# A change to a kernel

A Trainium2 kernel in raw Bass. Each change is traced through the code before it is run; then its result is given, and at the end why.

## The inputs

From the reference program:

~~~python
kernel_name = 'mk_gnn_preln_d4_gnn_r64_fdc7d8'
~~~

The reference program's inputs, by name, type and shape:

~~~text
x: float32 [50000, 128]
src: int32 [12500]
dst: int32 [12500]
L0_gnn_Ws_rel: float32 [4, 128, 128]
L0_gnn_bs_rel: float32 [4, 128]
L0_gnn_Ws_root: float32 [4, 128, 128]
L1_gnn_W1: float32 [128, 32]
L1_gnn_b1: float32 [32]
L1_gnn_W2: float32 [32, 32]
L1_gnn_b2: float32 [32]
L1_gnn_W3: float32 [32, 32]
L1_gnn_b3: float32 [32]
L1_gnn_Wlin: float32 [32, 128]
L1_gnn_blin: float32 [128]
L2_gnn_Wm1: float32 [256, 256]
L2_gnn_bm1: float32 [256]
L2_gnn_Wm2: float32 [256, 256]
L2_gnn_bm2: float32 [256]
L2_gnn_Wm3: float32 [256, 128]
L2_gnn_bm3: float32 [128]
L2_gnn_Wn1: float32 [256, 256]
L2_gnn_bn1: float32 [256]
L2_gnn_Wn2: float32 [256, 128]
L2_gnn_bn2: float32 [128]
~~~

## The kernel

This version passes the check below. Parts that the changes do not touch are left out, as marked.

~~~python
import numpy as np
import concourse.bass as bass
from concourse import mybir
from contextlib import ExitStack
F32 = mybir.dt.float32
I32 = mybir.dt.int32
U8 = mybir.dt.uint8
ALU = mybir.AluOpType
ACT = mybir.ActivationFunctionType
N = 50000
D = 128
E = 12500
HG = 32
LAYERS = 4
HOPS = 10
ALPHA = 0.1
EPS = 1e-5
P = 128
TPC = 4
CH = TPC * P
NCH = -(-E // CH)
NT = NCH * TPC
NE = NCH * CH
# ... lines 24 to 26 left out
class Events:
    def __init__(self, sem, names, chunks, lead=0):
        self.sem, self.names, self.chunks, self.lead = sem, names, chunks, lead
        self.size = len(names) * chunks
    def at(self, i, name, u, before=0):
        return i * self.size + ((self.lead - before) * self.size + self.names.index(name) * self.chunks + u + 1)
# ... lines 33 to 39 left out
    def sem(self, name):
        self.sems.append(self.nc.alloc_semaphore(name))
        return self.sems[-1]
# ... lines 43 to 45 left out
def load_weights(nc, a, sb, pb, sem):
# ... lines 47 to 50 left out
    root, rel = tile("root", [P, LAYERS, D]), tile("rel", [P, LAYERS, D])
    b_rel = tile("b_rel", [P, LAYERS])
    w1, wlin = tile("w1", [P, HG]), tile("wlin", [HG, D])
    w3t = tile("w3t", [HG, TPC, HG])
    bd2, wc = tile("bd2", [P, P]), tile("wc", [P, TPC, D])
    b3 = tile("b3", [HG, 1])
    b1row, b2row, bm3row = tile("b1row", [P, HG]), tile("b2row", [P, HG]), tile("bm3row", [P, D])
    wm1, wm2, wm3 = tile("wm1", [P, 2, 256]), tile("wm2", [P, 2, 256]), tile("wm3", [P, 2, D])
    wn1, wn2 = tile("wn1", [P, 2, 256]), tile("wn2", [P, 2, D])
# ... lines 60 to 65 left out
    power = tile("power", [P, CH // P * 2])
    with Phase(nc) as ctx:
        ps = ctx.enter_context(nc.psum_tensor("ps_setup", [P, 3, 512], F32))
# ... lines 69 to 91 left out
        for t in range(TPC):
            rows = slice(t * HG, (t + 1) * HG)
# ... lines 94 to 111 left out
        def _(pe):
            pe.wait_ge(loaded, 16 * (len(plain) + len(packed)))
            pe.wait_ge(summed, 1)
            pe.matmul(ps[:, 0, 0:D], w3t[:].rearrange("k t i -> k (t i)"), wlin[:], start=True, stop=True)
# ... lines 116 to 120 left out
        def _(dve):
# ... lines 122 to 126 left out
            dve.tensor_scalar(iso_b1[:], raw[:, 0:1], 0.5, None, ALU.mult)
            dve.tensor_scalar(iso_b2[:], raw[:, 1:2], 0.5, None, ALU.mult)
# ... lines 129 to 132 left out
            for t in range(TPC):
                g = slice(t * HG, (t + 1) * HG)
                ins = dve.tensor_copy(wc[g, t, :], ps[g, 0, 0:D])
            ins.then_inc(summed, 1)
            dve.wait_ge(summed, 2)
            dve.scalar_tensor_tensor(out=iso_b2[:], in0=ps[:, 1, 0:1], scalar=0.25, in1=iso_b2[:],
                                     op0=ALU.mult, op1=ALU.add)
            dve.tensor_tensor(bz[:], bz[:], raw[:, 2:3], ALU.add).then_inc(summed, 1)
            dve.wait_ge(summed, 3)
            dve.tensor_scalar(dst_bz[:], bz[:], 0.5, None, ALU.mult).then_inc(summed, 1)
            dve.wait_ge(folded, 2)
            dve.wait_ge(summed, 4)
            dve.scalar_tensor_tensor(out=iso_bz[:], in0=ps[:, 0, 0:1], scalar=0.25, in1=dst_bz[:],
                                     op0=ALU.mult, op1=ALU.add)
    return w
def isolated_rows(nc, a, w, name, chunks, passes, taps=None, slots=None):
    U = chunks
    whole = taps is None
    PE_ = (["t0"] + [f"l{l}" for l in range(LAYERS)] + ["tx1", "t1", "g1", "g2", "g3", "tx2", "t2", "na", "nb", "up"]
           + ["tx3"])
# ... lines 153 to 180 stand in the diff
        NTAP = 10
        if not whole:
            tap = [sb(f"tap{k}", [P, CH]) for k in range(2)]
            idx = [ctx.enter_context(nc.sbuf_tensor(f"{name}_idx{u}", [P, TPC], I32)) for u in range(U)]
            idx_in = sem("idx_in")
            tap_stored = [[sem(f"tap{k}_stored{u}") for u in range(U)] for k in range(2)]
        block = ctx.enter_context(nc.Block())
        last = passes - 1
        def wait(eng, ev, i, what, u):
            eng.wait_ge(ev.sem, ev.at(i, what, u))
        def loop(eng, body):
            if last:
                with eng.Fori(0, last) as i:
                    body(i)
            body(last)
        def row0(i, u):
            if isinstance(i, int) and whole:
                return min((i * U + u) * CH, N - CH)
            return i * (U * CH) + u * CH
        def dram(t, i, u):
            r0 = row0(i, u)
            rows = t[bass.ds(r0, CH), :] if not isinstance(r0, int) else t[r0:r0 + CH, :]
            return rows.rearrange("(p t) f -> p (t f)", t=TPC)
        @block.sync
        def _(sp):
            def body(i):
                if whole:
                    for u in range(U):
                        sp.wait_ge(x_used[u], i + 1)
                        sp.dma_start(xin[u][:], dram(a["x"], i, u)).then_inc(x_in[u], 16)
                    for u in range(U):
                        wait(sp, dve_ev, i, "o", u)
                        if not isinstance(i, int) or u < U - 1:
                            pass
                        else:
                            sp.wait_ge(stored[u - 1], 16 * (i + 2))
                        sp.dma_start(dram(a["out"], i, u), out[u][:]).then_inc(stored[u], 16)
# ... lines 218 to 224 stand in the diff
            for u in range(U):
                sp.sem_inc(stored[u], 16)
                if not whole:
                    for k in range(2):
                        sp.sem_inc(tap_stored[k][u], 16)
            loop(sp, body)
            for u in range(U):
                if whole:
                    sp.wait_ge(stored[u], 16 * passes + 16)
                else:
                    for k in range(2):
                        sp.wait_ge(tap_stored[k][u], 16 * passes * NTAP // 2 + 16)
        @block.gpsimd
        def _(pool):
            if not whole:
                def fetch(i):
                    for u in range(U):
# ... lines 242 to 245 left out
                        pool.sem_inc(held, 1)
                        for t in range(TPC):
                            pool.indirect_dma_start(
                                xin[u][:, t * D:(t + 1) * D], None, a["x"],
                                bass.IndirectOffsetOnAxis(idx[u][:, t:t + 1], 0),
                                bounds_check=bound, oob_is_err=False).then_inc(x_in[u], 16)
            bound = pool.to_reg(N - 1)
            def body(i):
                for k in range(4):
                    if k == 2 and not whole and i is not last:
                        fetch(i + 1)
                    for u in range(U):
                        wait(pool, dve_ev, i, f"ve{k}", u)
                        pool.tensor_tensor(rs[u][:], ve[u][:], w["power"][:, 0:TPC], ALU.pow).then_inc(pool_ev.sem, 1)
            if not whole:
                fetch(0)
            loop(pool, body)
        @block.tensor
        def _(pe):
# ... lines 265 to 271 stand in the diff
                done(ins)
            def back(src, u):
                for t in range(TPC):
                    c = slice(t * P, (t + 1) * P)
                    ins = pe.transpose(ps[u][:, c], src[:, c], w["ident"][:])
                done(ins)
            def body(i):
                us = range(U)
                for u in us:
                    to_features(i, u, 0)
                for l in range(LAYERS):
                    for u in us:
                        if l == 0:
                            wait(pe, act_ev, i, "h0", u)
# ... lines 286 to 292 stand in the diff
                            wait(pe, dve_ev, i, f"h{l}", u)
                            back(hT[u], u)
                for u in us:
                    wait(pe, dve_ev, i, f"h{LAYERS - 1}", u)
                    back(hT[u], u)
                for u in us:
                    to_features(i, u, 1)
                for u in us:
                    wait(pe, act_ev, i, "h1", u)
                    for t in range(TPC):
                        ins = pe.matmul(ps[u][t * HG:(t + 1) * HG, 0:P], w["w1"][:], hT[u][:, t * P:(t + 1) * P],
                                        start=True, stop=True)
                    done(ins)
                if not whole:
                    for u in us:
# ... lines 308 to 321 stand in the diff
                        wait(pe, dve_ev, i, "s2", u)
                        done(pe.transpose(ps[u][:, 0:P], xn[u][:, 0:P], w["ident"][:]))
                for u in us:
# ... lines 325 to 331 stand in the diff
                for u in us:
                    wait(pe, act_ev, i, "tT", u)
                    back(ex[u], u)
                for u in us:
                    to_features(i, u, 2)
                for b, what in ((0, "na"), (1, "nb")):
                    for u in us:
                        wait(pe, act_ev, i, "h2" if b == 0 else "na", u)
                        done(pe.matmul(ps[u][:], w["wn1"][:, 0, b * P:(b + 1) * P], hT[u][:], start=True, stop=True))
                for u in us:
                    wait(pe, act_ev, i, "nb", u)
                    for b in range(2):
                        ins = pe.matmul(ps[u][:], w["wn2"][:, b, :], nT[u][:, b, :], start=b == 0, stop=b == 1)
                    done(ins)
                for u in us:
                    wait(pe, act_ev, i, "uT", u)
                    back(em[u], u)
# ... lines 349 to 384 stand in the diff
            def done(ins):
                ins.then_inc(dve_ev.sem, 1)
            def layernorm(i, k, x, before, used=None):
                us = range(U)
                for u in us:
                    if before == "x_in":
                        dve.wait_ge(x_in[u], (16 if whole else 64) * (i + 1))
                    else:
                        wait(dve, dve_ev, i, before, u)
                    for t in range(TPC):
                        ins = dve.bn_stats(st[u][:, t, :], x[u][:, t * D:(t + 1) * D])
                        if used is not None and t == 0:
                            ins.then_inc(used[u], 1)
                    done(ins)
                wait(dve, dve_ev, i, f"st{k}", U - 1)
                dve.sem_inc(held, 1)
                for u in us:
                    for t in range(TPC):
                        ins = dve.bn_aggr(mv[u][:, t, :], st[u][:, t, :])
# ... lines 404 to 501 stand in the diff
def constants(nc, sb, n):
    c = {}
    HI = NODE_ROWS // P
    c["row_i"] = sb("c_row_i", [P, HI], I32)
    c["row"] = sb("c_row", [P, HI], F32)
    c["part_i"] = sb("c_part_i", [P, 1], I32)
    c["part"] = sb("c_part", [P, 1], F32)
    c["below"] = sb("c_below", [P, P], F32)
    c["above"] = sb("c_above", [P, P], F32)
    c["slot1"] = sb("c_slot1", [P, NT], I32)
    c["pos1"] = sb("c_pos1", [P, P], F32)
    c["pos1_i"] = sb("c_pos1_i", [P, P], I32)
    with Phase(nc) as ctx:
        counted = ctx.sem(f"iota_written{n}")
        cast = ctx.sem(f"iota_cast{n}")
        block = ctx.enter_context(nc.Block())
        @block.gpsimd
        def _(pool):
            pool.iota(c["row_i"][:], [[1, HI]], base=0, channel_multiplier=0)
            pool.iota(c["part_i"][:], [[1, 1]], base=0, channel_multiplier=1)
            pool.iota(c["slot1"][:], [[CH, NCH], [1, TPC]], base=1, channel_multiplier=TPC)
# ... lines 523 to 533 left out
def sort_edges(nc, a, w, c, pairs):
# ... lines 535 to 537 left out
    U = TPC
    with Phase(nc) as ctx:
        sb = lambda n, shape, dt=F32: ctx.enter_context(nc.sbuf_tensor("sort_" + n, shape, dt))
        sem = lambda n: ctx.sem("sort_" + n)
# ... lines 542 to 551 left out
        ring = lambda n, width, dt=F32: [sb(f"{n}{u}", [P, width], dt) for u in range(U)]
        hot_lo, hot_hi, lo_t, table = ring("hot_lo", P, BF), ring("hot_hi", HI, BF), ring("lo_t", P), ring("table", HI)
        same, looked, rank, base = ring("same", P), ring("looked", HI), ring("rank", 1), ring("base", 1)
        to, pair = ring("to", 1, I32), ring("pair", 2, I32)
# ... lines 556 to 562 left out
        hot = Events(sem("hot_made"), ["hot"], U)
        hot_used = [sem(f"hot_used{u}") for u in range(U)]
        copied, looked_up = sem("table_copied"), sem("looked_up")
        walk = Events(sem("dve_walk"), ["hot", "same", "rank", "base", "pair", "place"], U)
# ... lines 567 to 585 left out
        def _(pool):
            bound = pool.to_reg(NE)
            with pool.Fori(0, NCH) as i:
                for u in range(U):
                    pool.wait_ge(walk.sem, walk.at(i, "place", u))
                    pool.sem_inc(held, 1)
                    pool.indirect_dma_start(pairs, bass.IndirectOffsetOnAxis(to[u][:], 0), pair[u][:], None,
# ... lines 593 to 596 left out
        def _(pe):
            for u in range(U):
                pe.sem_inc(hot_used[u], 1)
# ... lines 600 to 603 left out
            pe.wait_ge(hot.sem, hot.at(0, "hot", 0))
            pe.matmul(ps_c[:, 0:HI], zero[:], hot_hi[0][:], start=True, stop=True, skip_group_check=True)
            with pe.Fori(0, NCH) as i:
                for u in range(U):
                    pe.wait_ge(hot.sem, hot.at(i, "hot", u))
# ... lines 609 to 616 left out
            with pe.Fori(0, NCH) as i:
                for u in range(U):
                    pe.wait_ge(walk.sem, walk.at(i, "hot", u))
# ... lines 620 to 624 left out
        def _(act):
            with act.Fori(0, NCH) as i:
                for u in range(U):
                    act.wait_ge(looked_up, i * U + (u + 1))
                    act.activation(table[u][:], ps_c[:, 0:HI], ACT.Identity).then_inc(copied, 1)
        @block.vector
        def _(dve):
# ... lines 632 to 668 left out
            linked(dve.tensor_tensor(upto[:], upto[:], total[:], ALU.subtract))
            dve.tensor_tensor(start[:], upto[:], ps_l[1][:, 0:HI], ALU.add).then_inc(started, 1)
            dve.wait_ge(b_in, 32)
            def tile_walk(i):
                def mine(name, u):
                    dve.wait_ge(walk.sem, walk.at(i, name, u))
                def done(ins):
                    ins.then_inc(walk.sem, 1)
                for u in range(U):
                    e = bass.ds(i * CH + u * P, P)
                    dve.tensor_scalar(lo_t[u][:], lo_b[:, e], c["part"][:], None, ALU.is_equal)
                    done(hot_rows(i, u, i * U + u))
                for u in range(U):
                    e = bass.ds(i * CH + u * P, P)
                    done(dve.tensor_scalar(same[u][:], dst_b[:, e], cols[:, 0, bass.ds(i * U + u, 1)], None,
                                           ALU.is_equal))
                for u in range(U):
                    mine("same", u)
                    done(dve.tensor_tensor_reduce(out=same[u][:], in0=same[u][:], in1=c["below"][:], scale=1.0,
                                                  scalar=1.0, op0=ALU.mult, op1=ALU.add, accum_out=rank[u][:]))
                for u in range(U):
                    dve.wait_ge(looked_up, i * U + (u + 2))
                    done(dve.tensor_tensor_reduce(out=looked[u][:], in0=ps_l[u][:, 0:HI], in1=hot_hi[u][:], scale=1.0,
                                                  scalar=0.0, op0=ALU.mult, op1=ALU.add, accum_out=base[u][:]))
                for u in range(U):
# ... lines 694 to 696 left out
                    done(dve.tensor_copy(pair[u][:, 1:2], src_c[:, bass.ds(i * U + u, 1)]))
                for u in range(U):
                    mine("base", u)
                    done(dve.tensor_tensor(to[u][:], base[u][:], rank[u][:], ALU.add))
# ... lines 701 to 703 left out
def edge_tables(nc, a, w, c, pairs, g, flat, mean_out):
    with Phase(nc) as ctx:
        t_ = lambda n, shape, dt=F32: ctx.enter_context(nc.sbuf_tensor("idx_" + n, shape, dt))
        sem = lambda n: ctx.sem("idx_" + n)
# ... lines 708 to 721 left out
        ps = [ctx.enter_context(nc.psum_tensor(f"idx_ps{k}", [P, 512], F32)) for k in range(6)]
# ... lines 723 to 773 left out
        def _(dve):
# ... lines 775 to 794 left out
            dve.tensor_tensor(f_idx[:], first[:], c["pos1"][0:NT, :], ALU.mult)
            linked(dve.tensor_tensor(l_idx[:], last[:], c["pos1"][0:NT, :], ALU.mult))
            linked(dve.tensor_scalar(far[:], last[:], -BIG, BIG, ALU.mult, ALU.add))
# ... lines 798 to 812 left out
            linked(dve.tensor_tensor(out_r[:, 2, :], l_idx[:], f_idx[:], ALU.subtract))
# ... lines 814 to 816 left out
            linked(dve.tensor_scalar(far[:], last[:], -float(FAR), float(FAR), ALU.mult, ALU.add))
# ... lines 818 to 829 left out
            dve.tensor_tensor(g["root_deg"][:], cols[:, 2, :], g["norm"][:], ALU.mult)
            dve.tensor_tensor(g["f1"][:], cols[:, 2, :], g["dinv"][:], ALU.mult)
            dve.wait_ge(b_in, 16)
            for t in range(NT):
                e = slice(t * P, (t + 1) * P)
                dve.tensor_scalar(mean[:, e], bc[:, e], cols[:, 0, t:t + 1], g["inv_deg"][:, t:t + 1],
                                  ALU.is_equal, ALU.mult)
# ... lines 837 to 841 left out
            linked(dve.tensor_scalar(tmp[:], found_f[:], 0.0, float(FAR), ALU.is_equal, ALU.mult))
# ... lines 843 to 853 left out
STAGES = {
# ... lines 855 to 859 left out
    "D": ["D_st", "D_ag", "D_ve", "D_rs", "D_nm", "D_xn", "D_t", "D_h", "D_na", "D_ra", "D_nb", "D_rb", "D_up", "D_u",
# ... lines 861 to 863 left out
class Track:
    def __init__(self, sem, names, first=0):
        self.sem, self.names, self.first = sem, names, first
    def begin(self, eng):
        if self.names:
            eng.sem_inc(self.sem, len(self.names))
    def at(self, i, name, before=0):
        n = len(self.names)
        return (i - self.first) * n + ((1 - before) * n + self.names.index(name) + 1)
def stream_tiles(sb):
    wide = lambda n: sb("all_" + n, [P, CH], F32)
# ... lines 875 to 877 left out
    b["D_n"] = sb("all_D_n", [P, 2, CH], F32)
# ... lines 879 to 884 left out
STREAM_PE = {"A": ["A_t", "A_l0", "A_l1"], "B": ["B_l2", "B_l3", "B_tx"],
             "C": ["C_t", "C_g1", "C_g2", "C_g3", "C_tx"], "D": ["D_t", "D_na", "D_nb", "D_up", "D_tx"], "E": []}
STREAM_ACT = {"A": ["A_xn", "A_h", "A_e0", "A_e1"], "B": ["B_e2", "B_e3"], "C": ["C_xn", "C_h", "C_s1", "C_s2", "C_s3"],
              "D": ["D_xn", "D_h", "D_ra", "D_rb", "D_u"], "E": ["E_xn"]}
STREAM_DVE = {"A": ["A_st", "A_ag", "A_ve", "A_nm", "A_m0", "A_h0", "A_m1", "A_h1"],
              "B": ["B_m2", "B_h2", "B_m3", "B_h3", "B_x"],
              "C": ["C_st", "C_ag", "C_ve", "C_nm", "C_x"],
              "D": ["D_st", "D_ag", "D_ve", "D_nm", "D_xa", "D_x"],
              "E": ["E_st", "E_ag", "E_ve", "E_nm", "E_o"]}
STREAM_POOL = {s: [f"{s}_rs"] if s in "ACDE" else [] for s in "ABCDE"}
class Stream:
    def __init__(self, nc, ctx, name, b, w, a, chunk0, first, ps):
        self.b, self.w, self.a, self.chunk0, self.ps = b, w, a, chunk0, ps
# ... lines 898 to 907 left out
    def wait(self, eng, e, what, i, before=0):
        t = self.tracks[e][what[0]]
        eng.wait_ge(t.sem, t.at(i, what, before))
    def mark(self, e, what, ins):
        ins.then_inc(self.tracks[e][what[0]].sem, 1)
    def rows(self, t, i, lag):
        chunk = self.chunk0 - lag + i
        r0 = min(chunk * CH, N - CH) if isinstance(i, int) else i * CH + (self.chunk0 - lag) * CH
        at = slice(r0, r0 + CH) if isinstance(r0, int) else bass.ds(r0, CH)
        return t[at, :].rearrange("(p t) f -> p (t f)", t=TPC)
def stream_sync(sp, s):
    b = s.b
    def load(stage, lag, freed):
        def step(i, active):
            s.wait(sp, *freed, i, before=1)
            sp.sem_inc(s.held, 1)
            sp.dma_start(b[stage + "_x"][:], s.rows(s.a["x"], i, lag)).then_inc(s.x_in[stage], 16)
        return step
    def store(i, active):
        s.wait(sp, "dve", "E_o", i)
        sp.sem_inc(s.held, 1)
# ... lines 929 to 932 left out
        def step(i, active):
            s.wait(pool, "dve", stage + "_ve", i)
            s.mark("pool", stage + "_rs", pool.tensor_tensor(s.b[stage + "_rs"][:], s.b[stage + "_ve"][:],
                                                             s.w["power"][:, 0:TPC], ALU.pow))
        return step
    return {f"{k}_rs": root(k) for k in "ACDE"}
def stream_tensor(pe, s):
    b, w = s.b, s.w
    steps = {}
    def turn(what, src, waits):
        def step(i, active):
            for e, v in waits:
                s.wait(pe, e, v, i)
            if what in ("A_t", "C_t", "D_t"):
                s.wait(pe, "dve", {"A": "A_h1", "C": "C_x", "D": "D_xa"}[what[0]], i, before=1)
            for t in range(TPC):
                e = slice(t * P, (t + 1) * P)
                ins = pe.transpose(s.ps[what[0]][:, e], src[:, e], w["ident"][:])
            s.mark("pe", what, ins)
        steps[what] = step
    def product(what, lhsT, rhs, waits, n=CH):
        def step(i, active):
            for e, v, before in waits:
                s.wait(pe, e, v, i, before)
            for k, (l, r) in enumerate(zip(lhsT, rhs)):
                ins = pe.matmul(s.ps[what[0]][:, 0:n], l, r, start=k == 0, stop=k == len(lhsT) - 1)
            s.mark("pe", what, ins)
        steps[what] = step
# ... lines 961 to 988 left out
def stream_scalar(act, s):
    b, w = s.b, s.w
    steps = {}
    def step(what, to, func, producer, n=CH, freed=None, **kw):
        def run(i, active):
            s.wait(act, "pe", producer, i)
            if freed:
                s.wait(act, *freed, i, before=1)
            s.mark("act", what, act.activation(to, s.ps[what[0]][:, 0:n], func, **kw))
        steps[what] = run
    def normalise(stage, x, last_use=None):
        def run(i, active):
            s.wait(act, "dve", stage + "_nm", i)
            if last_use:
                s.wait(act, *last_use, i, before=1)
            for t in range(TPC):
                e = slice(t * D, (t + 1) * D)
                ins = act.activation(b[stage + "_xn"][:, e], x[:, e], ACT.Relu, bias=b[stage + "_nm"][:, t:t + 1],
                                     scale=b[stage + "_rs"][:, t:t + 1])
            s.mark("act", stage + "_xn", ins)
        steps[stage + "_xn"] = run
    normalise("A", b["A_x"], ("dve", "A_m1"))
    normalise("C", b["B_out"], ("pe", "C_t"))
    normalise("D", b["C_out"], ("dve", "D_xa"))
    normalise("E", b["D_out"], ("dve", "E_o"))
    step("A_h", b["A_h"][:], ACT.Relu, "A_t")
    for st, l in (("A", 0), ("A", 1), ("B", 2), ("B", 3)):
        step(f"{st}_e{l}", b["A_xn" if st == "A" else "B_ex"][:], ACT.Exp, f"{st}_l{l}", bias=w["b_rel"][:, l:l + 1])
    step("C_h", b["C_h"][:], ACT.Relu, "C_t")
    step("C_s1", b["C_s"][:], ACT.Tanh, "C_g1", P, bias=w["iso_b1"][:], scale=0.5)
    step("C_s2", b["C_u"][:], ACT.Tanh, "C_g2", P, bias=w["iso_b2"][:], scale=0.25)
    step("C_s3", b["C_h"][:], ACT.Tanh, "C_g3", bias=w["iso_bz"][:], scale=0.25)
    step("D_h", b["D_h"][:], ACT.Relu, "D_t")
    step("D_ra", b["D_n"][:, 0, :], ACT.Relu, "D_na", freed=("dve", "D_x"), bias=w["bn1"][:, 0:1])
    step("D_rb", b["D_n"][:, 1, :], ACT.Relu, "D_nb", bias=w["bn1"][:, 1:2])
    step("D_u", b["D_h"][:], ACT.Identity, "D_up", bias=w["bn2h"][:])
    return steps
def stream_vector(dve, s):
    b, w = s.b, s.w
    steps = {}
    def norm(stage, x, made, turned=None):
        st, mv, ve, rs = (b[stage + n] for n in ("_st", "_mv", "_ve", "_rs"))
# ... lines 1031 to 1035 left out
        def aggregate(i, active):
            s.wait(dve, "dve", stage + "_st", i)
            dve.sem_inc(s.held, 1)
# ... lines 1039 to 1051 left out
    def simple(what, waits, op, after=None):
        def step(i, active):
            for e, v, before in waits:
                s.wait(dve, e, v, i, before)
            if after and after[1][0] in active:
                s.wait(dve, *after, i)
            s.mark("dve", what, op())
        steps[what] = step
    def elu(stage, l, ex, m, to, after=None):
# ... lines 1061 to 1070 left out
    def x1(i, active):
# ... lines 1072 to 1081 left out
    norm("D", b["C_out"], lambda i: s.wait(dve, "dve", "C_x", i, before=1))
# ... lines 1083 to 1094 left out
U = 5
# ... lines 1096 to 1131 left out
    def add(s, engine, takes, seen, after, after_last=()):
# ... lines 1133 to 1140 left out
        before = None
# ... lines 1142 to 1169 left out
    for st in stages:
        before = None
# ... lines 1172 to 1190 left out
    for s, (_, _, _, after, _) in g.items():
# ... lines 1192 to 1254 left out
def slot_pass(nc, a, w, g, kind, shared, stream_plan, table=None, ahead=None, out_table=None, xd=None,
# ... lines 1256 to 1260 left out
    width = HG if gcn else D
# ... lines 1262 to 1271 left out
    with Phase(nc) as ctx:
        def sb(n, shape, dt=F32):
            return [ctx.enter_context(nc.sbuf_tensor(f"{name}_{n}{u}", shape, dt)) for u in range(U)]
        sem = lambda n: ctx.sem(f"{name}_{n}")
# ... lines 1276 to 1278 left out
        if kind == "start":
            xr, xn = wide("xr"), wide("xn")
            rows = xn
        elif kind in ("layer", "layer3"):
            V, aggT, em = wide("V"), wide("aggT"), wide("em")
            ex, hT, xn, rows = aggT, aggT, em, em
# ... lines 1285 to 1288 left out
        elif gcn:
            V, aggT, own, bA, bB, bU = sb("V", [P, P]), wide("aggT"), *(sb(n, [P, P]) for n in ("own", "bA", "bB", "bU"))
            if kind == "gcn3":
                xr, xn = wide("xr"), wide("xn")
                ex = rows = xn
            else:
                rows = sb("rows", [P, P])
        elif kind == "edge":
            mB, mA, hT, xr, hr = sb("mB", [P, 2, CH]), sb("mA", [P, 2, CH]), wide("hT"), wide("xr"), wide("hr")
            V, aggT = half_of(mB, 0), half_of(mB, 1)
            em, ex, xn, rows = half_of(mA, 0), half_of(mA, 1), hT, hr
# ... lines 1300 to 1306 left out
        st, mv = sb("st", [P, TPC, 6]), sb("mv", [P, TPC, 2])
        ve, rs, nm = (sb(n, [P, TPC]) for n in ("ve", "rs", "nm"))
        idx = sb("idx", [P, TPC], I32)
        banks = [ctx.enter_context(nc.psum_tensor(f"{name}_ps{k}", [P, CH], F32)) for k in range(4)]
        ps = [banks[u % 4] for u in range(U)]
# ... lines 1312 to 1320 left out
        def wait(eng, e, what, i, u, before=0):
            eng.wait_ge(tracks[e][u].sem, tracks[e][u].at(i, what, before))
# ... lines 1323 to 1328 left out
        def run(eng, steps, before=None):
# ... lines 1330 to 1366 left out
        def _(sp):
            def ahead_of(i, u):
# ... lines 1369 to 1371 left out
                sp.sem_inc(held, 1)
                sp.dma_start(mean[u][:], shared["mean"][:, cols(i, u)]).then_inc(z_in[u], 16)
                sp.dma_start(V[u][:, 0:TPC * width], chunk_rows(ahead[rep], i, u)).then_inc(z_in[u], 16)
            def load(i, u):
                if has_x:
# ... lines 1377 to 1380 left out
                    sp.sem_inc(held, 1)
                    sp.dma_start(xr[u][:], chunk_rows(xd, i, u)).then_inc(x_in[u], 16)
                if kind == "edge":
                    sp.wait_ge(row_out[u], i * 16 + 16)
                    sp.sem_inc(held, 1)
                    wait(sp, "dve", "c", i, u, before=1)
                    sp.sem_inc(held, 1)
                    sp.dma_start(hr[u][:], chunk_rows(rows_in, i, u)).then_inc(x_in[u], 16)
                if gcn:
                    wait(sp, "dve", "b", i, u, before=1)
                    sp.sem_inc(held, 1)
                    sp.dma_start(own[u][:], chunk_rows(rows_in, i, u)).then_inc(x_in[u], 16)
            def store(i, u):
                if makes_x:
                    wait(sp, "dve", "st" if kind == "start" else "x", i, u)
                    sp.sem_inc(held, 1)
                    sp.dma_start(chunk_rows(xd, i, u), xr[u][:]).then_inc(x_out[u], 16)
                if kind != "last_hop":
                    wait(sp, *(("dve", "row") if "row" in steps_ else ("act", "xn")), i, u)
                    sp.sem_inc(held, 1)
                    sp.dma_start(chunk_rows(out_table[rep], i, u), rows[u][:, 0:row_width]).then_inc(row_out[u], 16)
            for u in range(U):
                sp.sem_inc(x_out[u], 16)
                if kind != "last_hop":
                    sp.sem_inc(row_out[u], 16)
            sp.sem_inc(stream.stored, 16)
# ... lines 1407 to 1411 left out
            sp.wait_ge(stream.stored, 16 + 16 * sum("E" in x for x in active_in))
        @block.gpsimd
        def _(pool):
            bound = pool.to_reg((N if kind == "start" else NE) - 1)
            begin("pool", pool)
            def gather(i, u, t):
                if t == 0:
                    if kind == "start":
                        wait(pool, "dve", "st", i, u, before=1)
# ... lines 1421 to 1425 left out
                    pool.sem_inc(held, 1)
                    if kind == "start":
                        pool.wait_ge(x_out[u], i * 16 + 16)
                        pool.sem_inc(held, 1)
                        wait(pool, "act", "xn", i, u, before=1)
                    else:
                        pool.wait_ge(z_in[u], i * 32 + 32)
                    pool.sem_inc(held, 1)
                to, sem_, of = (xr[u], x_in[u], a["x"]) if kind == "start" else (V[u], v_in[u], table[rep])
# ... lines 1435 to 1437 left out
            def root(i, u):
                wait(pool, "dve", "ve", i, u)
# ... lines 1440 to 1449 left out
        def _(pe):
            begin("pe", pe)
            first_pe = next(n for n in steps_ if engine_of(n) == "pe")
            def step(what, waits, op):
                def run_(i, u):
                    for e, v in waits:
                        if e == "v_in":
                            pe.wait_ge(v_in[u], i * 64 + 64)
                        elif e == "mean_in":
                            pe.wait_ge(z_in[u], i * 32 + 32)
                        else:
                            wait(pe, e, v, i, u)
                    if what == first_pe:
                        wait(pe, *LAST_READ[kind], i, u, before=1)
                        if u == 0:
                            wait(pe, *LAST_READ[kind], i, 4, before=1)
                        if u == 4:
                            wait(pe, *LAST_READ[kind], i, 0)
                    if what == "tr":
                        pe.sem_inc(held, 1)
                    mark("pe", u, op(i, u))
                return run_
# ... lines 1472 to 1549 left out
        def _(act):
            begin("act", act)
            def normalise(i, u):
                wait(act, "dve", "nm", i, u)
                if kind == "start":
                    act.wait_ge(row_out[u], i * 16 + 16)
                    wait(act, "pe", "t", i, u, before=1)
                for t in range(TPC):
                    e = slice(t * D, (t + 1) * D)
                    ins = act.activation(xn[u][:, e], xr[u][:, e], ACT.Relu, bias=nm[u][:, t:t + 1],
                                         scale=rs[u][:, t:t + 1])
                mark("act", u, ins)
            def step(to, func, producer, n=CH, freed=None, **kw):
                def run_(i, u):
                    wait(act, "pe", producer, i, u)
                    if kind == "gcn3" and producer == "z":
                        act.wait_ge(row_out[u], i * 16 + 16)
                        wait(act, "pe", "t", i, u, before=1)
                    if freed:
                        wait(act, *freed, i, u, before=1)
                    mark("act", u, act.activation(to(i, u), ps[u][:, 0:n], func, **kw))
                return run_
# ... lines 1572 to 1601 left out
        def _(dve):
# ... lines 1603 to 1632 left out
            def aggregate(i, u):
                wait(dve, "dve", "st", i, u)
                dve.sem_inc(held, 1)
# ... lines 1636 to 1638 left out
            def add_eps(i, u):
                wait(dve, "dve", "ag", i, u)
                wait(dve, "act", "xn", i, u, before=1)
                mark("dve", u, dve.tensor_scalar(ve[u][:], mv[u][:, :, 1], EPS, None, ALU.add))
            def shift(i, u):
                wait(dve, "pool", "rs", i, u)
                mark("dve", u, dve.scalar_tensor_tensor(out=nm[u][:], in0=mv[u][:, :, 0], scalar=-1.0, in1=rs[u][:],
                                                        op0=ALU.mult, op1=ALU.mult))
            def step(waits, op, free_rows=False):
                def run_(i, u):
                    for e, v in waits:
                        if e == "x_in":
                            dve.wait_ge(x_in[u], i * v + v)
                        else:
                            wait(dve, e, v, i, u)
                    if free_rows:
                        stored(i, u)
                    mark("dve", u, op(i, u))
                return run_
# ... lines 1658 to 1736 left out
def complete_slots(nc, YT, dst_flat):
    T = NT - 1
    with Phase(nc) as ctx:
        sb = lambda n, shape: ctx.enter_context(nc.sbuf_tensor("fix_" + n, shape, F32))
# ... lines 1741 to 1744 left out
        bc_in, done = ctx.sem("fix_dst_in"), ctx.sem("fix_done")
# ... lines 1746 to 1750 left out
        def _(dve):
# ... lines 1752 to 1754 left out
            def step(ins):
                nonlocal count
                count += 1
                ins.then_inc(done, 1)
                dve.wait_ge(done, count)
# ... lines 1760 to 1774 left out
            for c in range(NCH):
                n = min(TPC, T - c * TPC)
                u = c % 2
                at, wide = slice(c * CH, c * CH + n * P), slice(0, n * P)
# ... lines 1779 to 1784 left out
                dve.tensor_tensor(YT[:, at], YT[:, at], mask[u][:, wide], ALU.subtract).then_inc(done, 1)
# ... lines 1786 to 1792 left out
def gnn_kernel(nc, a):
    with ExitStack() as ctx:
        sb = lambda name, shape, dt: ctx.enter_context(nc.sbuf_tensor(name, shape, dt))
# ... lines 1796 to 1815 left out
        step = lambda kind, **kw: slot_pass(nc, a, w, g, kind, shared, next(plans), **kw)
# ... lines 1817 to 1849 left out
~~~

## The check

Each version is built for the chip and then run in the instruction-level simulator with its race detector on. The run must end, and the outputs must be finite and agree with the reference within bounds. A version can fail by a data race, a semaphore race, a deadlock, NaN or inf, wrong values, a read of memory that it has not written, or a refusal by the build. The simulator fills memory that was never written with NaN and refuses most reads of bytes that still belong to an earlier tile.

## Change 1, to the kernel above

~~~diff
--- before.py
+++ after.py
@@ -153,28 +153,29 @@
     if not whole:
         PE_ = ["t0", "l0", "p1", "l1", "p2", "l2", "p3", "l3", "tx1", "t1", "g1", "pg", "ps1", "g2", "ps2", "g3",
                "tx2", "t2", "na", "nb", "up", "tx3"]
-    ACT_ = ["h0", "e0", "e1", "e2", "e3", "h1", "s1", "s2", "tT", "h2", "na", "nb", "uT"]
+    ACT_ = ["xn0", "h0", "e0", "e1", "e2", "e3", "xn1", "h1", "s1", "s2", "tT", "xn2", "h2", "na", "nb", "uT", "xn3"]
     if not whole:
-        ACT_ = ["h0", "e0", "e1", "e2", "e3", "h1", "pg", "s1", "s2", "tT", "h2", "na", "nb", "uT"]
-    ln = [[f"st{k}", f"ag{k}", f"ve{k}", f"xn{k}"] for k in range(4)]
+        ACT_ = ["xn0", "h0", "q0", "e0", "q1", "e1", "q2", "e2", "q3", "e3", "xn1", "h1", "pg", "s1", "q4", "q5", "s2",
+                "q6", "tT", "xn2", "h2", "q7", "na", "nb", "uT", "xn3", "q8", "q9"]
+    ln = [[f"st{k}", f"ag{k}", f"ve{k}", f"nm{k}"] for k in range(4)]
     elu = [[f"m{l}", f"h{l}"] for l in range(LAYERS)]
     if whole:
-        DVE_ = ln[0] + sum(elu, []) + ["x1"] + ln[1] + ["x2"] + ln[2] + ["x3a", "x3"] + ln[3] + ["r", "o"]
+        DVE_ = ln[0] + sum(elu, []) + ["x1"] + ln[1] + ["x2"] + ln[2] + ["x3a", "x3"] + ln[3] + ["o"]
     else:
-        DVE_ = (ln[0] + ["q0"] + elu[0] + ["q1"] + elu[1] + ["q2"] + elu[2] + ["q3"] + elu[3] + ["x1"] + ln[1]
-                + ["q4", "s1", "q5", "s2", "q6", "x2"] + ln[2] + ["q7", "x3a", "x3"] + ln[3] + ["q8", "q9"])
+        DVE_ = ln[0] + sum(elu, []) + ["x1"] + ln[1] + ["s1", "s2", "x2"] + ln[2] + ["x3a", "x3"] + ln[3]
     with Phase(nc) as ctx:
         sb = lambda n, shape: [ctx.enter_context(nc.sbuf_tensor(f"{name}_{n}{u}", shape, F32)) for u in range(U)]
         sem = lambda n: ctx.sem(f"{name}_{n}")
         xin, xw, xn, ex, em, hT, out = (sb(n, [P, CH]) for n in ("xin", "xw", "xn", "ex", "em", "hT", "out"))
         sT, sU, nT = sb("sT", [P, P]), sb("sU", [P, P]), sb("nT", [P, 2, CH])
-        st, mv, ve, rs = sb("st", [P, TPC, 6]), sb("mv", [P, TPC, 2]), sb("ve", [P, TPC]), sb("rs", [P, TPC])
+        st, mv = sb("st", [P, TPC, 6]), sb("mv", [P, TPC, 2])
+        ve, rs, nm = (sb(n, [P, TPC]) for n in ("ve", "rs", "nm"))
         ps = [ctx.enter_context(nc.psum_tensor(f"{name}_ps{u}", [P, CH], F32)) for u in range(U)]
         x_in = [sem(f"x_in{u}") for u in range(U)]
         x_used = [sem(f"x_used{u}") for u in range(U)]
         stored = [sem(f"stored{u}") for u in range(U)]
         pe_ev = Events(sem("pe_done"), PE_, U)
-        act_ev = Events(sem("act_done"), ACT_, U)
+        act_ev = Events(sem("act_done"), ACT_, U, 1)
         dve_ev = Events(sem("dve_done"), DVE_, U)
         pool_ev = Events(sem("pool_done"), [f"rs{k}" for k in range(4)], U)
         held = sem("held")
@@ -218,7 +219,7 @@
                 else:
                     for k in range(NTAP):
                         for u in range(U):
-                            wait(sp, dve_ev, i, f"q{k}", u)
+                            wait(sp, act_ev, i, f"q{k}", u)
                             wide = taps[k].shape[1] == D
                             src = tap[k % 2][u][:] if wide else tap[k % 2][u][:, 0:P]
                             sp.dma_start(dram(taps[k], i, u), src).then_inc(tap_stored[k % 2][u], 16)
@@ -265,7 +266,7 @@
             def done(ins):
                 ins.then_inc(pe_ev.sem, 1)
             def to_features(i, u, k):
-                wait(pe, dve_ev, i, f"xn{k}", u)
+                wait(pe, act_ev, i, f"xn{k}", u)
                 for t in range(TPC):
                     c = slice(t * P, (t + 1) * P)
                     ins = pe.transpose(ps[u][:, c], xn[u][:, c], w["ident"][:])
@@ -286,7 +287,7 @@
                         else:
                             wait(pe, dve_ev, i, f"h{l - 1}", u)
                             if not whole:
-                                wait(pe, dve_ev, i, f"q{l}", u)
+                                wait(pe, act_ev, i, f"q{l}", u)
                         done(pe.matmul(ps[u][:], w["root"][:, l, :], hT[u][:], start=True, stop=True))
                     if not whole and l < LAYERS - 1:
                         for u in us:
@@ -308,14 +309,14 @@
                         wait(pe, act_ev, i, "s1", u)
                         done(pe.transpose(ps[u][:, P:2 * P], sU[u][:], w["ident"][:]))
                     for u in us:
-                        wait(pe, dve_ev, i, "q4", u)
+                        wait(pe, act_ev, i, "q4", u)
                         wait(pe, dve_ev, i, "s1", u)
                         done(pe.transpose(ps[u][:, 0:P], sU[u][:], w["ident"][:]))
                 for u in us:
                     if whole:
                         wait(pe, act_ev, i, "s1", u)
                     else:
-                        wait(pe, dve_ev, i, "q5", u)
+                        wait(pe, act_ev, i, "q5", u)
                     done(pe.matmul(ps[u][:, 0:P], w["bd2"][:], sT[u][:], start=True, stop=True))
                 if not whole:
                     for u in us:
@@ -325,7 +326,7 @@
                     if whole:
                         wait(pe, act_ev, i, "s2", u)
                     else:
-                        wait(pe, dve_ev, i, "q6", u)
+                        wait(pe, act_ev, i, "q6", u)
                     for t in range(TPC):
                         ins = pe.matmul(ps[u][:, t * P:(t + 1) * P], w["wc"][:, t, :], sU[u][:], start=True, stop=True)
                     done(ins)
@@ -349,36 +350,67 @@
             loop(pe, body)
         @block.scalar
         def _(act):
+            act.sem_inc(act_ev.sem, act_ev.size)
             def step(i, u, what, out_ap, func, producer, **kw):
                 wait(act, pe_ev, i, producer, u)
                 act.activation(out_ap, ps[u][:, 0:out_ap.shape[1]], func, **kw).then_inc(act_ev.sem, 1)
+            def normalise(i, k, x):
+                for u in range(U):
+                    wait(act, dve_ev, i, f"nm{k}", u)
+                    for t in range(TPC):
+                        c = slice(t * D, (t + 1) * D)
+                        ins = act.activation(xn[u][:, c], x[u][:, c], ACT.Relu, bias=nm[u][:, t:t + 1],
+                                             scale=rs[u][:, t:t + 1])
+                    ins.then_inc(act_ev.sem, 1)
+            def to_tap(i, k, source, waits, func=ACT.Identity, width=CH, **kw):
+                for u in range(U):
+                    for ev, what in waits:
+                        wait(act, ev, i, what, u)
+                    act.wait_ge(tap_stored[k % 2][u], i * (16 * NTAP // 2) + 16 * (k // 2 + 1))
+                    act.activation(tap[k % 2][u][:, 0:width], source(u), func, **kw).then_inc(act_ev.sem, 1)
             def body(i):
                 us = range(U)
-                for u in us:
-                    step(i, u, "h0", hT[u][:], ACT.Relu, "t0")
+                normalise(i, 0, xin)
+                for u in us:
+                    step(i, u, "h0", hT[u][:], ACT.Identity, "t0")
+                if not whole:
+                    to_tap(i, 0, lambda u: xn[u][:], [(act_ev, "xn0")])
                 for l in range(LAYERS):
+                    if l and not whole:
+                        to_tap(i, l, lambda u: ps[u][:], [(pe_ev, f"p{l}")])
                     for u in us:
                         step(i, u, f"e{l}", ex[u][:], ACT.Exp, f"l{l}", bias=w["b_rel"][:, l:l + 1])
-                for u in us:
-                    step(i, u, "h1", hT[u][:], ACT.Relu, "t1")
+                normalise(i, 1, xw)
+                for u in us:
+                    step(i, u, "h1", hT[u][:], ACT.Identity, "t1")
                 if not whole:
                     for u in us:
                         step(i, u, "pg", sU[u][:], ACT.Identity, "g1")
                 for u in us:
                     step(i, u, "s1", sT[u][:], ACT.Tanh, "g1", bias=w["iso_b1"][:], scale=0.5)
-                for u in us:
-                    if not whole:
-                        wait(act, pe_ev, i, "ps1", u)
+                if not whole:
+                    to_tap(i, 4, lambda u: ps[u][:, P:2 * P], [(pe_ev, "pg")], width=P)
+                    to_tap(i, 5, lambda u: ps[u][:, 0:P], [(pe_ev, "ps1")], width=P)
+                for u in us:
                     step(i, u, "s2", sU[u][:], ACT.Tanh, "g2", bias=w["iso_b2"][:], scale=0.25)
+                if not whole:
+                    to_tap(i, 6, lambda u: ps[u][:, 0:P], [(pe_ev, "ps2")], width=P)
                 for u in us:
                     step(i, u, "tT", ex[u][:], ACT.Tanh, "g3", bias=w["iso_bz"][:], scale=0.25)
-                for u in us:
-                    step(i, u, "h2", hT[u][:], ACT.Relu, "t2")
+                normalise(i, 2, xw)
+                for u in us:
+                    step(i, u, "h2", hT[u][:], ACT.Identity, "t2")
+                if not whole:
+                    to_tap(i, 7, lambda u: xn[u][:], [(act_ev, "xn2")])
                 for b, what in ((0, "na"), (1, "nb")):
                     for u in us:
                         step(i, u, what, nT[u][:, b, :], ACT.Relu, what, bias=w["bn1"][:, b:b + 1])
                 for u in us:
                     step(i, u, "uT", em[u][:], ACT.Identity, "up", bias=w["bn2h"][:])
+                normalise(i, 3, xw)
+                if not whole:
+                    to_tap(i, 8, lambda u: xn[u][:], [(act_ev, "xn3")])
+                    to_tap(i, 9, lambda u: xn[u][:], [(act_ev, "xn3")], scale=ALPHA)
             loop(act, body)
         @block.vector
         def _(dve):
@@ -404,98 +436,56 @@
                     done(ins)
                 for u in us:
                     wait(dve, dve_ev, i, f"ag{k}", u)
+                    if k:
+                        wait(dve, act_ev, i, f"xn{k - 1}", u)
+                    else:
+                        dve.wait_ge(act_ev.sem, act_ev.at(i, ACT_[-1], u, before=1))
                     done(dve.tensor_scalar(ve[u][:], mv[u][:, :, 1], EPS, None, ALU.add))
                 for u in us:
                     wait(dve, pool_ev, i, f"rs{k}", u)
-                    for t in range(TPC):
-                        c = slice(t * D, (t + 1) * D)
-                        ins = dve.tensor_scalar(xn[u][:, c], x[u][:, c], mv[u][:, t, 0:1], rs[u][:, t:t + 1],
-                                                ALU.subtract, ALU.mult)
-                    done(ins)
-            def to_tap(i, k, make):
-                for u in range(U):
-                    dve.wait_ge(tap_stored[k % 2][u], i * (16 * NTAP // 2) + 16 * (k // 2 + 1))
-                    done(make(u, tap[k % 2][u]))
+                    done(dve.scalar_tensor_tensor(out=nm[u][:], in0=mv[u][:, :, 0], scalar=-1.0, in1=rs[u][:],
+                                                  op0=ALU.mult, op1=ALU.mult))
             def body(i):
                 us = range(U)
                 layernorm(i, 0, xin, "x_in")
-                if not whole:
-                    def make0(u, to):
-                        wait(dve, dve_ev, i, "xn0", u)
-                        return dve.tensor_scalar(to[:], xn[u][:], 0.0, None, ALU.max)
-                    to_tap(i, 0, make0)
                 for l in range(LAYERS):
                     for u in us:
                         wait(dve, act_ev, i, f"e{l}", u)
                         done(dve.tensor_scalar(em[u][:], ex[u][:], 1.0, -1.0, ALU.min, ALU.add))
                     for u in us:
                         wait(dve, dve_ev, i, f"m{l}", u)
-                        if l > 0 or not whole:
-                            pass
                         done(dve.scalar_tensor_tensor(out=hT[u][:], in0=ps[u][:], scalar=w["b_rel"][:, l:l + 1],
                                                       in1=em[u][:], op0=ALU.add, op1=ALU.max))
-                    if not whole and l < LAYERS - 1:
-                        def make(u, to, l=l):
-                            wait(dve, pe_ev, i, f"p{l + 1}", u)
-                            return dve.tensor_copy(to[:], ps[u][:])
-                        to_tap(i, l + 1, make)
                 for u in us:
                     wait(dve, pe_ev, i, "tx1", u)
                     done(dve.tensor_tensor(xw[u][:], ps[u][:], xin[u][:], ALU.add))
                 layernorm(i, 1, xw, "x1", x_used)
                 if not whole:
-                    def make4(u, to):
-                        wait(dve, pe_ev, i, "pg", u)
-                        return dve.tensor_copy(to[:, 0:P], ps[u][:, P:2 * P])
-                    to_tap(i, 4, make4)
                     for u in us:
                         wait(dve, act_ev, i, "s1", u)
+                        wait(dve, pe_ev, i, "pg", u)
                         done(dve.tensor_scalar(sU[u][:], sT[u][:], 0.5, 0.5, ALU.mult, ALU.add))
-                    def make5(u, to):
-                        wait(dve, pe_ev, i, "ps1", u)
-                        return dve.tensor_copy(to[:, 0:P], ps[u][:, 0:P])
-                    to_tap(i, 5, make5)
                     for u in us:
                         wait(dve, act_ev, i, "s2", u)
                         done(dve.tensor_scalar(xn[u][:, 0:P], sU[u][:], 0.5, 0.5, ALU.mult, ALU.add))
-                    def make6(u, to):
-                        wait(dve, pe_ev, i, "ps2", u)
-                        return dve.tensor_copy(to[:, 0:P], ps[u][:, 0:P])
-                    to_tap(i, 6, make6)
                 for u in us:
                     wait(dve, pe_ev, i, "tx2", u)
                     done(dve.scalar_tensor_tensor(out=xw[u][:], in0=ps[u][:], scalar=0.5, in1=xw[u][:],
                                                   op0=ALU.mult, op1=ALU.add))
                 layernorm(i, 2, xw, "x2")
-                if not whole:
-                    def make7(u, to):
-                        wait(dve, dve_ev, i, "xn2", u)
-                        return dve.tensor_scalar(to[:], xn[u][:], 0.0, None, ALU.max)
-                    to_tap(i, 7, make7)
                 for u in us:
                     wait(dve, pe_ev, i, "tx3", u)
-                    done(dve.scalar_tensor_tensor(out=ex[u][:], in0=xn[u][:], scalar=0.0, in1=ps[u][:],
-                                                  op0=ALU.max, op1=ALU.add))
+                    done(dve.tensor_tensor(ex[u][:], xn[u][:], ps[u][:], ALU.add))
                 for u in us:
                     wait(dve, dve_ev, i, "x3a", u)
                     done(dve.tensor_tensor(xw[u][:], xw[u][:], ex[u][:], ALU.add))
                 layernorm(i, 3, xw, "x3")
                 if whole:
                     for u in us:
-                        wait(dve, dve_ev, i, "xn3", u)
-                        done(dve.tensor_scalar(ex[u][:], xn[u][:], 0.0, ALPHA, ALU.max, ALU.mult))
-                    for u in us:
-                        wait(dve, dve_ev, i, "r", u)
+                        wait(dve, act_ev, i, "xn3", u)
                         dve.wait_ge(stored[u], 16 * i + 16)
-                        done(dve.tensor_tensor(out[u][:], xw[u][:], ex[u][:], ALU.add))
-                else:
-                    def make8(u, to):
-                        wait(dve, dve_ev, i, "xn3", u)
-                        return dve.tensor_scalar(to[:], xn[u][:], 0.0, None, ALU.max)
-                    to_tap(i, 8, make8)
-                    def make9(u, to):
-                        return dve.tensor_scalar(to[:], xn[u][:], 0.0, ALPHA, ALU.max, ALU.mult)
-                    to_tap(i, 9, make9)
+                        done(dve.scalar_tensor_tensor(out=out[u][:], in0=xn[u][:], scalar=ALPHA, in1=xw[u][:],
+                                                      op0=ALU.mult, op1=ALU.add))
             for u in range(U):
                 dve.sem_inc(x_used[u], 1)
             loop(dve, body)
~~~

### Trace

1. Hunks in order.
 - Names: `ACT_` gains xn0..xn3 and, when not whole, q0..q9. `DVE_` loses the xn, q and r names and gains nm. `nm` tiles are added. `act_ev` gets lead 1.
 - sync: tap stores wait on `act_ev` q names.
 - tensor: waits on xn and q move from `dve_ev` to `act_ev`.
 - scalar: an initial `sem_inc`, `normalise`, `to_tap`, Relu becomes Identity on h0/h1/h2, and the explicit `ps1` wait goes.
 - vector: `ve` waits on act, `nm` replaces the xn write, taps go, x3a and o are rewritten.

2. Do the counts match the issue order on ACT? Whole body: normalise 0, h0, e0..e3, normalise 1, h1, s1, s2, tT, normalise 2, h2, na, nb, uT, normalise 3. This is `ACT_` exactly, 17 names with U increments each. `normalise` increments only on the last of four activations, so once per u.
 Not whole: xn0, h0, q0, e0, q1, e1, q2, e2, q3, e3, xn1, h1, pg, s1, q4, q5, s2, q6, tT, xn2, h2, q7, na, nb, uT, xn3, q8, q9. `if l and not whole` puts q1..q3 in front of e1..e3 and skips l=0. All 28 agree.

3. Do the counts match on DVE? The body gives st, ag, ve, nm; m0,h0..m3,h3; x1; ln1; (s1, s2); x2; ln2; x3a; x3; ln3; (o). The whole list has no s1 and s2, and the body gates them with `if not whole`. The lists agree.

4. Lead. `at` gives i*size + size + idx*U + u + 1 for normal waits. `act.sem_inc(act_ev.sem, act_ev.size)` supplies the first size, so xn0 for u=0 at i=0 is met at size+1, the first increment that an activation makes. With `before=1`, i=0 and 17 names, the wait is 16U+u+1, at most 17U, met by the initial increment alone. At i=1 it is 17U+16U+u+1, exactly xn3 of pass 0 for that u. At the last pass the same formula applies with an int. Every other wait on `act_ev` goes through `at`, so the lead is uniform. No increment from another engine reaches this semaphore in the printed code, and ACT is strict FIFO.

5. Are rs, nm and ve protected now that ACT reads rs and nm? ACT reads them in xn{k}. The next rs write is on Pool after `wait(pool, dve_ev, i, f"ve{k}", u)`, and ve{k} waits on `xn{k - 1}`, or on `ACT_[-1]` of the previous pass for k=0. The next nm write follows the rs wait. Both writes are therefore after the ACT reads. nm reads mv, written by bn_aggr; the DVE waits for `ag{k}` before ve, which covers the same-engine read after write. ACT waits for nm{k}, which itself waited for rs{k}, so both operands have landed.

6. xn writers and readers.
 - xn0 of pass i+1 waits nm0, which comes after o (whole) on the DVE counter. When not whole, ve0 also waits for q9.
 - - xn1 follows nm1, after x1 and tx1, so t0's transposes have read xn; q0 is earlier on ACT than e0, and the DVE waited for e0 before nm1.
 - Not whole: DVE s2 writes `xn[u][:, 0:P]` after ACT s2, which follows g2 and h1, so t1 is done. PE ps2 then reads it. xn2 waits nm2, after x2 and tx2, and PE did ps2 earlier.
 - xn3 waits nm3, after x3a read xn; x3a waited for tx3, after uT, after q7.
 No gap remains.

7. xin and xw are now read by ACT too. xin: normalise 0 finishes before t0, hence before tx1, x1, and the `x_used` increment on layernorm 1's bn_stats. Sync refills only after `x_used`. For the Pool fetch the deciding wait is among left-out lines; the increment that marks xin free is still the same late one. xw: x2 rewrites it after tx2, and ACT issued xn1 before tT which feeds tx2. x3 follows tx3, after xn2. x1 of the next pass follows ve0's wait on the end of ACT's pass.

8. Bank `ps[u]` with taps on ACT.
 - l loop: p{l} transposes hT after dve h{l-1}, which has finished reading the bank. q{l} reads after p{l}; the matmul l{l} waits for act q{l}. Then e, m, h in sequence. ACT and DVE never read the bank together.
 - pg/ps1: PE pg waits act s1 and writes columns P:2P; q4 reads them; PE ps1 waits q4 and dve s1; q5 reads; g2 waits q5; s2 reads; ps2 comes after dve s2; q6 reads; g3 waits q6.
 - x1, x2 and x3a read ps on the DVE; the next PE write after each waits for xn1, xn2 or the next pass's xn0, each behind an nm later on the DVE counter.

9. sU after the removed `ps1` wait: could ACT s2 overwrite sU while PE ps1 reads it? s2 waits for g2, and PE matmuls complete in program order, with ps1 before g2. g2 itself waited for q5, which waited for ps1. That closes it. DVE s1 overwrites sU while PE pg may read it: the new `wait(dve, pe_ev, i, "pg", u)` replaces the wait the old q4 gave.

10. Tap buffers. `to_tap` keeps the threshold: i=0, k=0 needs 16 (initial), k=2 needs 32, k=8 needs 80; i=1, k=0 needs 96 = 16 + 5*16. Each buffer has one store in flight. The store waits for q{k} on ACT. Sync issues taps in order k, u, as ACT makes them, so q{k} waits only on stores whose q is already done: no cycle. ve0's wait on q9 needs only earlier stores, k=7 at the latest, so it closes too.

11. Could the new ve{k} wait block? xn{k-1} needs nm{k-1}, already issued. On PE, t{k} waits xn{k}, which needs nm{k}, which needs rs{k}, which needs ve{k}. Pool at k=2 fetches first, needing `x_used` from layernorm 1, already past. No cycle.

12. Values. scale=rs, bias=-mean*rs under Relu gives relu((x-mean)*rs), so the transposed copy needs only Identity; x3a adds xn directly; o is xn*ALPHA + xw, the old r plus xw. q0, q7 and q8 copy the rectified xn, q9 scales by ALPHA. q1..q3 and q4..q6 copy the same ps columns as before. The rounding change is fp32-level.
 DVE o: xw came from x3, whose wait is in ln3; `wait(dve, act_ev, i, "xn3", u)` covers xn; `stored` covers out.

13. Legality. ACT may read SBUF and PSUM and take `[P,1]` pointer scale and bias, as the Trainium skill's ScalarE page states. x3a has one PSUM input. `nm` adds 16 bytes per u, small growth. The operand form `mv[u][:, :, 0]` is legal: the partition step is one row and the free step is 2.

14. Weighing: no failing place was found. The riskiest new access is ACT's read of nm and rs against their rewrite for the next layernorm or pass, closed by the ve wait on `xn{k - 1}` or on `ACT_[-1]` with `before=1`. The left-out fetch lines are the remaining uncertainty. The forecast is a pass.

Verdict before the run: it passes the check (chance of passing: 90 in 100).

### Result

The version passed the check.

## Why change 1 passed

A near version failed with a data race:

~~~text
RaceCondition: Single-core race (core 0)
READ(src_sU0) without proper synchronization with prior op WRITE(src_sU0) which is DVE instruction #2114, but this READ is only synchronized with DVE instructions through #2113.
Prior Instruction I-6359 : DVE TensorScalarPtr wait:S[src_act_done]>=R[DVE_tmp_6356] out=[dt.float32@src_sU0_set:[[128, 128], [1, 128]]] in=[dt.float32@src_sT0_set:[[128, 128], [1, 128]], 0.5, 0.5] op0=AluOpType.mult reverse0=False op1=AluOpType.add reverse1=False apply_transpose=False is_tensor_scalar_addr=False is_scalar_tensor_tensor=False is_tensor_tensor_scan=False negate_second_output=False  update:S[src_dve_done]++1
[cut]
~~~

From that version to this one:

~~~diff
--- before.py
+++ after.py
@@ -176,5 +176,5 @@
         stored = [sem(f"stored{u}") for u in range(U)]
         pe_ev = Events(sem("pe_done"), PE_, U)
-        act_ev = Events(sem("act_done"), ACT_, U)
+        act_ev = Events(sem("act_done"), ACT_, U, 1)
         dve_ev = Events(sem("dve_done"), DVE_, U)
         pool_ev = Events(sem("pool_done"), [f"rs{k}" for k in range(4)], U)
@@ -351,4 +351,5 @@
         @block.scalar
         def _(act):
+            act.sem_inc(act_ev.sem, act_ev.size)
             def step(i, u, what, out_ap, func, producer, **kw):
                 wait(act, pe_ev, i, producer, u)
@@ -438,4 +439,6 @@
                     if k:
                         wait(dve, act_ev, i, f"xn{k - 1}", u)
+                    else:
+                        dve.wait_ge(act_ev.sem, act_ev.at(i, ACT_[-1], u, before=1))
                     done(dve.tensor_scalar(ve[u][:], mv[u][:, :, 1], EPS, None, ALU.add))
                 for u in us:
@@ -461,4 +464,5 @@
                     for u in us:
                         wait(dve, act_ev, i, "s1", u)
+                        wait(dve, pe_ev, i, "pg", u)
                         done(dve.tensor_scalar(sU[u][:], sT[u][:], 0.5, 0.5, ALU.mult, ALU.add))
                     for u in us:
~~~

The easiest place to break was `sU` in the tap variant. ACT writes it under `pg`, PE's `pg` transpose reads it, and DVE's `s1` overwrites it with `dve.tensor_scalar(sU[u][:], sT[u][:], 0.5, 0.5, ALU.mult, ALU.add)`. Before the change, `make4` held DVE with `wait(dve, pe_ev, i, "pg", u)` and stood just before that write. Moving the tap to ACT removes this wait. The new copy of the same wait, directly before the write, restores the order.

The near version has only `wait(dve, act_ev, i, "s1", u)` there. PE's `pg` also starts from ACT `s1`, so nothing orders read against write. The message names DVE TensorScalarPtr #2114 writing `src_sU0` from `src_sT0` after a wait on `src_act_done`, exactly this line. The reader is cut off. It is likely PE's `pg` transpose, since the `ps1` transpose waits for DVE `s1` and would be ordered with #2114. The rule comes from the message: a read must be ordered with the write.

The near version also lacks the `act_ev` lead and the `ve0` wait. In the tap variant these order the next pass's rewrite of `rs` and `nm` after `xn3`. That hazard follows from the code; as a separate failure it is not run.

On a chip. No chip run of this version is shown, and a pass in the simulator leaves that open.

The trace in hindsight. Step 9 decided it: it found that the new `pg` wait replaces the one the old `q4` gave, before DVE `s1` overwrites `sU`. Recounted: 28 tap-variant ACT names, 17 whole ones, tap thresholds 16, 32, 80 and 96, and the `before=1` values in step 4 all hold. Step 14 ranked `nm` and `rs` as the riskiest access; the near version's message instead concerns `sU`, though the `ve0` wait is needed too. Steps 7 and 11 rested partly on the left-out `fetch` lines; the pass settles for the checker that the refill of `xin` is ordered and does not deadlock.

To carry over. When a copy moves to another engine, list every wait it carried and check whether a later write on the old engine relied on it, above all when that write reuses a buffer a third engine still reads.
